# A change to a kernel

A Trainium2 kernel in raw Bass. Each change is traced through the code before it is run; then its result is given, and at the end why.

## The inputs

From the reference program:

~~~python
kernel_name = 'mk_gnn_resnorm_d4_gnn_r32_eda0b3'
~~~

The reference program's inputs, by name, type and shape:

~~~text
x: float32 [3125, 64]
src: int32 [100000]
dst: int32 [100000]
edge_attr_16: float32 [100000, 16]
edge_attr_64: float32 [100000, 64]
edge_attr_9: float32 [100000, 9]
edge_type_64: int32 [100000]
edge_weight1: float32 [100000, 1]
L0_gnn_W_l: float32 [64, 64]
L0_gnn_b_l: float32 [64]
L0_gnn_W_r: float32 [64, 64]
L0_gnn_b_r: float32 [64]
L0_gnn_W_e: float32 [16, 64]
L0_gnn_att: float32 [4, 16]
L0_gnn_bias: float32 [64]
L0_gnn_gamma: float32 [64]
L0_gnn_beta: float32 [64]
L1_gnn_Wq: float32 [64, 128]
L1_gnn_Cqk: float32 [64, 9, 128]
L1_gnn_Cv: float32 [64, 9, 128]
L1_gnn_k_w1: float32 [64, 64]
L1_gnn_k_b1: float32 [64]
L1_gnn_k_w2: float32 [64, 128]
L1_gnn_k_b2: float32 [128]
L1_gnn_v_w1: float32 [64, 64]
L1_gnn_v_b1: float32 [64]
L1_gnn_v_w2: float32 [64, 128]
L1_gnn_v_b2: float32 [128]
L1_gnn_W_out: float32 [128, 64]
L1_gnn_W_self: float32 [64, 64]
L1_gnn_gamma: float32 [64]
L1_gnn_beta: float32 [64]
L2_gnn_Wq: float32 [64, 64]
L2_gnn_bq: float32 [64]
L2_gnn_Wk: float32 [64, 64]
L2_gnn_bk: float32 [64]
L2_gnn_Wv: float32 [64, 64]
L2_gnn_bv: float32 [64]
L2_gnn_Wo: float32 [64, 64]
L2_gnn_bo: float32 [64]
L2_gnn_Wf: float32 [64, 64]
L2_gnn_bf: float32 [64]
L2_gnn_gamma: float32 [64]
L2_gnn_beta: float32 [64]
L3_gnn_basis: float32 [64, 64, 64]
L3_gnn_comp: float32 [64, 64]
L3_gnn_bias: float32 [64]
L3_gnn_res_w: float32 [64, 64]
L3_gnn_res_b: float32 [64]
L3_gnn_gamma: float32 [64]
L3_gnn_beta: float32 [64]
~~~

## The kernel

This version passes the check below. Parts that the changes do not touch are left out, as marked.

~~~python
import concourse.bass as bass
from concourse import mybir
from contextlib import ExitStack
F32 = mybir.dt.float32
I32 = mybir.dt.int32
BF16 = mybir.dt.bfloat16
F32R = mybir.dt.float32r
ALU = mybir.AluOpType
ACT = mybir.ActivationFunctionType
AX = mybir.AxisListType
NODES, EDGES, D = 3125, 100000, 64
P = 128
# ... lines 13 to 16 left out
J = 784
NCH = J // C
EPAD = P * J
RELS = 64
SH = 9
# ... lines 22 to 27 left out
assert NP * K == NODES and NCH % 2 == 0 and EPAD >= EDGES
# ... lines 29 to 39 left out
def graph_kernel(nc, x, dst_shifted, src, ea16, ea64t, ea9, etype, ew, w64, we, cfix, w2, b1, b2, wout, vecs, basis,
# ... lines 41 to 60 left out
    with top:
# ... lines 62 to 88 left out
        def phase_semaphore(name):
            sem = nc.alloc_semaphore(unique(name))
# ... lines 91 to 105 left out
            def wait(self, back=0):
                self.eng.wait_ge(self.sem, self.base + (self.n - back))
# ... lines 108 to 110 left out
        def chunks(eng, step, peeled=2):
            for t in range(peeled):
                step(t, t // 2, t % 2, t == 0, False)
            with eng.Fori(peeled // 2, NCH // 2 - 1) as n:
                step(n * 2, n, 0, False, False)
                step(n * 2 + 1, n, 1, False, False)
            step(NCH - 2, NCH // 2 - 1, 0, False, False)
            step(NCH - 1, NCH // 2 - 1, 1, False, True)
        def wait(eng, sem, value):
            if not isinstance(value, int) or value > 0:
                eng.wait_ge(sem, value)
                if eng is nc.sync and not isinstance(value, int):
                    eng.sem_inc(parked, 1)
# ... lines 124 to 133 left out
        with ExitStack() as ctx:
# ... lines 135 to 156 left out
            with nc.Block() as block:
# ... lines 158 to 213 left out
                def _(v):
# ... lines 215 to 223 left out
                    for half in range(2):
                        ks = slice(13 * half, 13 * half + 13)
# ... lines 226 to 485 left out
        def before(n, b):
            return n - (1 - b)
        class Edges:
# ... lines 489 to 579 left out
            def gathers(self, pool):
                def step(t, n, b, first, last):
# ... lines 582 to 585 left out
                    for c in range(C):
                        for g, (tab, _, which) in enumerate(self.tables):
                            pool.indirect_dma_start(
                                out=self.G[g][b][:, c, :], out_offset=None, in_=tab,
                                in_offset=bass.IndirectOffsetOnAxis(ap=self.IDX[which][b][:, c:c + 1], axis=0),
# ... lines 591 to 692 left out
            def drain_stores(self, act):
                for b in range(2):
                    wait(act, self.stored[b], NCH // 2 * 16)
        def edges_0(src_ap):
            with ExitStack() as ctx:
# ... lines 698 to 703 left out
                WKV = e.pair("WKV", [P, C, 256])
# ... lines 705 to 720 left out
                with nc.Block() as block:
                    @block.sync
                    def _(sp):
# ... lines 724 to 738 left out
                        def store_weights(t, n, b):
                            wait(sp, wkv_out, t * 4 + 4)
                            sp.dma_start(row_view(wkv_tab, t), WKV[b][:, :, :]).then_inc(wkv_stored[b], 16)
# ... lines 742 to 755 left out
                        for b in range(2):
                            store_weights(NCH - 2 + b, NCH // 2 - 1, b)
                        for b in range(2):
                            wait(sp, wkv_stored[b], NCH // 2 * 16)
                        wait(sp, spread_q_zeroed, NCH * 16)
# ... lines 761 to 812 left out
                    def _(act):
# ... lines 814 to 828 left out
                        def take_weights(t, n, b, early):
                            if not early:
                                wait(act, wkv_stored[b], n * 16)
                            for cc in range(4):
                                wait(act, wkv_done, t * 4 + (cc + 1))
                                nc.scalar.activation(WKV[b][:, 2 * cc:2 * cc + 2, :].rearrange("p c n -> p (c n)"),
# ... lines 835 to 969 left out
        def edges_1(src_ap):
            with ExitStack() as ctx:
                e = Edges(ctx, 1, [(x1_tab, 64, "src")], {"src": src_ap})
                S9, WKV = e.pair("S9", [P, C, SH + 1]), e.pair("WKV", [P, C, 256])
# ... lines 974 to 982 left out
                RW = e.pair("RW", [P, C, 256])
# ... lines 984 to 986 left out
                COLS = [e.bank(f"COLS{i}") for i in range(4)]
                xs_ready, staged, evacuated, split = (e.sem("xs_ready"), e.sem("staged"), e.sem("evacuated"),
                                                      e.sem("split"))
                col_done, col_used = e.sem("col_done"), e.sem("col_used")
# ... lines 991 to 997 left out
                with nc.Block() as block:
                    @block.sync
                    def _(sp):
# ... lines 1001 to 1005 left out
                        def step(t, n, b, first, last):
# ... lines 1007 to 1009 left out
                            if not first:
                                wait(sp, col_used, t * 4 - 4)
                            sp.dma_start(WKV[b][:, :, :], row_view(wkv_tab, t)).then_inc(wkv_in[b], 16)
# ... lines 1013 to 1018 left out
                    def _(pool):
# ... lines 1020 to 1024 left out
                        def ask(t, n, b):
                            wait(pool, wkv_in[b], (n + 1) * 16)
                            wait(pool, q_expanded, t + 1)
                            nc.gpsimd.tensor_tensor(WKV[b][:, :, 0:128], WKV[b][:, :, 0:128], Q[b][:, :, :], ALU.mult)\
                              .then_inc(asked, 1)
                        def messages(t, n, b):
                            wait(pool, e.exps_ready, t + 1)
                            wait(pool, col_used, t * 4 + 4)
                            wait(pool, e.scanned, t)
                            nc.gpsimd.tensor_tensor(
                                e.MSG[:, 0:128, 1:1 + C].rearrange("p (h c) j -> p h c j", c=CH),
                                RW[b][:, :, 128:256].rearrange("p j (h c) -> p h c j", c=CH),
                                e.EX[b][:, 1, :, :].unsqueeze(2).to_broadcast([P, 8, CH, C]), ALU.mult)\
                              .then_inc(weighted, 1)
                        def step(t, n, b, first, last):
# ... lines 1040 to 1055 left out
                            if not first:
                                ask(t - 1, before(n, b), 1 - b)
                        chunks(pool, step, 4)
                        messages(NCH - 4, NCH // 2 - 2, 0)
                        ask(NCH - 1, NCH // 2 - 1, 1)
                        for t in range(NCH - 3, NCH):
                            messages(t, t // 2, t % 2)
                    @block.tensor
                    def _(pe):
# ... lines 1065 to 1082 left out
                        def column(t, b, h, c, first):
                            which = 2 * h + c // 2
                            if c == 0:
                                wait(pe, evacuated, t * 10 + (5 * h + WHOLE))
                            if c % 2 == 0 and not first:
                                wait(pe, col_used, t * 4 + (which - 3))
                            edges_ = slice(c * P, (c + 1) * P)
                            acc = COLS[which][:, (c % 2) * 256:(c % 2 + 1) * 256]
# ... lines 1091 to 1093 left out
                                wait(pe, split, (t * 2 + (h + 1)) * (5 - WHOLE))
                            for k in range(5 - WHOLE):
                                hi = XHI[h][:, k, edges_]
                                nc.tensor.matmul(acc, hi, CHI[:, k, :], start=(WHOLE + k == 0), stop=False)
                                last = nc.tensor.matmul(acc, hi, CLO[:, k, :], start=False, stop=(k == 4 - WHOLE))
                                if k < 4 - WHOLE:
                                    nc.tensor.matmul(acc, XLO[h][:, k, edges_], CHI[:, k, :], start=False,
                                                     stop=False)
                            if c % 2 == 1:
                                last.then_inc(col_done, 1)
                        def half_step(t, b, h, first, column_before):
                            wait(pe, xs_ready, t * 2 + (h + 1))
                            turn(t, b, h, 0, first)
                            turn(t, b, h, 1, first)
                            column_before(0)
                            turn(t, b, h, 2, first)
                            turn(t, b, h, 3, first)
                            column_before(1)
                            turn(t, b, h, 4, first)
                            column_before(2)
                            column_before(3)
                        def step(t, n, b, first, last):
                            if first:
                                half_step(0, 0, 0, True, lambda c: None)
                            else:
                                half_step(t, b, 0, False,
                                          lambda c: column(t - 1, 1 - b, 1, c, isinstance(t, int) and t == 1))
                            half_step(t, b, 1, first, lambda c: column(t, b, 0, c, first))
                        chunks(pe, step)
                        for c in range(4):
                            column(NCH - 1, 1, 1, c, False)
                    @block.scalar
                    def _(act):
                        wait(act, e.ready, e.N_READY)
                        def evacuate(t, b, h, first):
                            if not first:
                                wait(act, col_done, t * 4 - (2 if h == 0 else 0))
                            for k in range(5):
                                wait(act, staged, t * 10 + (5 * h + k + 1))
                                nc.scalar.activation(XF[h][:, k, :] if k < WHOLE else XHI[h][:, k - WHOLE, :],
                                                     RING[ring(h, k, b)][:, :], ACT.Copy).then_inc(evacuated, 1)
                        def step(t, n, b, first, last):
                            evacuate(t, b, 0, first)
                            evacuate(t, b, 1, first)
                            if not isinstance(t, int) or t >= 2:
                                e.store_rows(act, t - 2, n - 1, b, isinstance(t, int) and t < 4)
                            if not first:
                                e.factors(act, t - 1, before(n, b), 1 - b, isinstance(t, int) and t == 1)
                        chunks(act, step, 4)
                        e.store_rows(act, NCH - 2, NCH // 2 - 1, 0, False)
                        e.factors(act, NCH - 1, NCH // 2 - 1, 1, False)
                        e.store_rows(act, NCH - 1, NCH // 2 - 1, 1, False)
                        e.drain_stores(act)
                    @block.vector
                    def _(v):
                        wait(v, e.ready, e.N_READY)
                        wait(v, w_in, 16 * 3)
                        nc.vector.tensor_copy(CHI[:, :, :], CF[:, WHOLE:5, :]).then_inc(rounded, 1)
                        wait(v, rounded, 1)
                        nc.vector.tensor_tensor(CLO[:, :, :], CF[:, WHOLE:5, :], CHI[:, :, :].bitcast(F32),
                                                ALU.subtract).then_inc(c_split, 1)
                        def outer(t, n, b, first, half):
                            if half == 0:
                                wait(v, e.rows_in[0][b], (n + 1) * (16 * C))
                                wait(v, e.attr_in[b], (n + 1) * 16)
                            if not first:
                                wait(v, staged, t * 10 - (5 if half == 0 else 0))
                            j = slice(4 * half, 4 * half + 4)
                            nc.vector.tensor_tensor(
                                XS[:, j, :, :],
                                e.G[0][b][:, j, :].unsqueeze(2).to_broadcast([P, 4, SH + 1, 64]),
                                S9[b][:, j, :].unsqueeze(3).to_broadcast([P, 4, SH + 1, 64]), ALU.mult)\
                              .then_inc(xs_ready, 1)
                        def lows(t, b, h, first):
                            if not first:
                                wait(v, col_done, t * 4 - (2 if h == 0 else 0))
                            for k in range(WHOLE, 5):
                                rows = slice(0, P) if k < 4 else slice(64, P)
                                hi = XHI[h][rows, k - WHOLE, :]
                                wait(v, evacuated, t * 10 + (5 * h + k + 1))
# ... lines 1174 to 1188 stand in the diff
                                wait(v, first_q_in, 16)
                            wait(v, q_in[b], (n + 1) * 16)
                            wait(v, here, t * 2 + 2)
                            row = FIRST_Q[:, :] if first else Q[1 - b][:, C - 1, :]
                            for j in range(C):
                                ins = nc.vector.scalar_tensor_tensor(out=Q[b][:, j, :], in0=row,
                                                                     scalar=SAME_HERE[b][:, j:j + 1],
                                                                     in1=Q[b][:, j, :], op0=ALU.mult, op1=ALU.add)
                                row = Q[b][:, j, :]
                                if j < C - 1:
                                    st.then(ins)
                            ins.then_inc(q_expanded, 1)
                        def logits(t, n, b, first):
                            st = Steps(v, e.a_steps, t * 6)
                            wait(v, col_used, (t + 1) * 4)
                            if not first:
                                wait(v, e.args_ready, t)
                            e.breaks(st, t)
                            st.do(nc.vector.tensor_reduce(e.LG[:, :, 1:1 + C].rearrange("p h j -> p j h"),
                                                          RW[b][:, :, 0:128].rearrange("p j (h c) -> p j h c", c=CH),
                                                          AX.X, ALU.add))
                            e.maxima(v, st, t, n, b, first)
                            assert st.n == 6, st.n
                        def sums(t, n, b, first):
                            st = Steps(v, e.b_steps, t * 2)
                            wait(v, e.decays_ready, t * 2 + 2)
                            wait(v, e.scanned, t)
                            st.do(nc.vector.tensor_copy(e.MSG[:, 128:136, 1:1 + C], e.EX[b][:, 1, :, :]))
                            st.do(nc.vector.tensor_copy(e.MSG[:, :, 0:1], SC[1 - b][:, :, C:C + 1]))
                            wait(v, weighted, t + 1)
                            st.wait()
                            if not first:
                                wait(v, e.copied_out, (t - 1) * 2)
                            flat = lambda ap: ap.rearrange("p r j -> p (r j)")
                            nc.vector.tensor_tensor_scan(flat(SC[b][:, :, :]), flat(e.DEC[b][:, :, :]),
                                                         flat(e.MSG[:, :, :]), 0.0, ALU.mult, ALU.add)\
                                .then_inc(e.scanned, 1)
                            wait(v, e.scanned, t + 1)
                        def step(t, n, b, first, last):
                            if first:
# ... lines 1229 to 1251 stand in the diff
            H, R, WD = HEADS[layer], SUMS[layer], ROW[layer]
            FE = H * CH
            has_weights = R > FE
            groups = H // 4
            GR = 64 + 4 * has_weights
            with ExitStack() as ctx:
                def s(name):
                    return phase_semaphore(name)
                def bank(name):
                    return ctx.enter_context(nc.psum_tensor(unique(name), [P, 512], F32))
                GN = sb("GN", [P, K, WD], F32, ctx)
                GC = sb("GC", [P, K, WD], F32, ctx)
                MX = sb("MX", [P, K, H], F32, ctx)
                Y = sb("Y", [P, K, 64], F32, ctx)
                SQ = sb("SQ", [P, K, 64], F32, ctx)
                AT = sb("AT", [P, K * P], F32, ctx)
                LROW = sb("LROW", [P, 3, GR], F32, ctx)
                CT = sb("CT", [P, 3, P], F32, ctx)
                CW = sb("CW", [P, 5, P], F32, ctx)
                CS = sb("CS", [P, 2, 1 + P], F32, ctx)
                CROW = sb("CROW", [P, WD], F32, ctx)
                SM = sb("SM", [P, 8, 64], F32, ctx)
                SN = sb("SN", [P, 6, K], F32, ctx)
                TP = [bank("TP0"), bank("TP1")]
                CP, CB, PB = bank("CP"), bank("CB"), bank("PB")
                PO = [bank("PO0"), bank("PO1")]
                dve, carried = s("dve"), s("carried")
                rows_in, carry_in, stored = s("rows_in"), s("carry_in"), s("stored")
                c_rows, c_tp, c_arg, c_exp, c_sum, c_back, c_row = (s("c_rows"), s("c_tp"), s("c_arg"), s("c_exp"),
                                                                    s("c_sum"), s("c_back"), s("c_row"))
                merge_arg, merge_exp, agg_ready, agg_t, agg_c, agg_mm, agg_add = (
                    s("merge_arg"), s("merge_exp"), s("agg_ready"), s("agg_t"), s("agg_c"), s("agg_mm"), s("agg_add"))
                bn_part, bn_sum, bn_var, bn_sd = s("bn_part"), s("bn_sum"), s("bn_var"), s("bn_sd")
                ln_var, ln_sd, gelu_in, gelu_out, done = s("ln_var"), s("ln_sd"), s("gelu_in"), s("gelu_out"), s("done")
                tab = carry_tabs[layer]
                project_agg = layer in (1, 2)
                units = GROUPS
                N = slice(0, NP)
                with nc.Block() as block:
                    @block.gpsimd
                    def _(pool):
                        for k in range(K):
                            pool.indirect_dma_start(
                                out=GN[N, k, :], out_offset=None, in_=scan_tabs[layer],
                                in_offset=bass.IndirectOffsetOnAxis(ap=END_AT[N, k:k + 1], axis=0),
                            ).then_inc(rows_in, 16)
                            if k == 12:
                                pool.wait_ge(carries_nulled, 16 * 4)
                                pool.wait_ge(c_row, groups)
                                pool.indirect_dma_start(
                                    out=tab, in_=CROW[:, :], in_offset=None,
                                    out_offset=bass.IndirectOffsetOnAxis(ap=CARRY_AT[:, 0:1], axis=0),
                                    bounds_check=NPAD - 1, oob_is_err=False).then_inc(carried, 16)
                    @block.sync
                    def _(sp):
                        sp.wait_ge(carried, 16)
                        sp.dma_start(GC[:, :, :], tab.rearrange("(p k) f -> p k f", k=K)).then_inc(carry_in, 16)
                        if layer == 3:
                            sp.wait_ge(done, 1)
                            sp.dma_start(out.rearrange("(p k) f -> p k f", k=K), X[N, :, :]).then_inc(stored, 16)
                            sp.wait_ge(stored, 16)
                    @block.tensor
                    def _(pe):
                        for g in range(groups):
                            pe.wait_ge(c_rows, g + 1)
                            for n in range(3):
                                last = nc.tensor.transpose(CP[0:GR, n * P:(n + 1) * P], LROW[:, n, :], IDENT[:, :])
                            last.then_inc(c_tp, 1)
                            pe.wait_ge(c_sum, g + 1)
                            nc.tensor.transpose(CB[:, 0:GR], CS[0:GR, 0, 0:P], IDENT[0:GR, 0:GR]).then_inc(c_back, 1)
                            nc.tensor.transpose(CB[:, P:P + GR], CS[0:GR, 1, 0:P], IDENT[0:GR, 0:GR])\
                              .then_inc(c_back, 1)
                        if project_agg:
                            weights = WO_T[:, :] if layer == 1 else wcol("Wo")
                            pe.wait_ge(agg_ready, 1)
                            for u, (k0, m) in enumerate(units):
                                if u >= 2:
                                    pe.wait_ge(agg_c, u - 1)
                                for c in range(m):
                                    last = nc.tensor.transpose(TP[u % 2][0:FE, c * P:c * P + NP],
# ... lines 1332 to 1527 left out
def kernel(**inputs):
# ... lines 1529 to 1539 left out
    arrays = {
# ... lines 1541 to 1544 left out
        "ea64t": padded(a["edge_attr_64"], EPAD).reshape(P, NCH, C // 2, 2, 64).transpose(1, 3, 4, 2, 0)
                 .reshape(NCH, P, 4 * P),
# ... lines 1547 to 1571 left out
~~~

## The check

Each version is built for the chip and then run in the instruction-level simulator with its race detector on. The run must end, and the outputs must be finite and agree with the reference within bounds. A version can fail by a data race, a semaphore race, a deadlock, NaN or inf, wrong values, a read of memory that it has not written, or a refusal by the build. The simulator fills memory that was never written with NaN and refuses most reads of bytes that still belong to an earlier tile.

## Change 1, to the kernel above

~~~diff
--- before.py
+++ after.py
@@ -1174,15 +1174,14 @@
                                 nc.vector.tensor_tensor(XLO[h][:, k - WHOLE, :] if k < 4 else hi,
                                                         RING[ring(h, k, b)][rows, :], hi.bitcast(F32),
                                                         ALU.subtract).then_inc(split, 1)
-                        def products(t, n, b, half):
-                            if half == 0:
+                        def product(t, n, b, which):
+                            if which == 0:
                                 wait(v, asked, t + 1)
-                            for which in (2 * half, 2 * half + 1):
-                                two = slice(2 * which, 2 * which + 2)
-                                wait(v, col_done, t * 4 + (which + 1))
-                                nc.vector.tensor_tensor(RW[b][:, two, :],
-                                                        COLS[which][:, :].rearrange("p (c n) -> p c n", c=2),
-                                                        WKV[b][:, two, :], ALU.mult).then_inc(col_used, 1)
+                            two = slice(2 * which, 2 * which + 2)
+                            wait(v, col_done, t * 4 + (which + 1))
+                            nc.vector.tensor_tensor(RW[b][:, two, :],
+                                                    COLS[which][:, :].rearrange("p (c n) -> p c n", c=2),
+                                                    WKV[b][:, two, :], ALU.mult).then_inc(col_used, 1)
                         def expand_q(t, n, b, first):
                             st = Steps(v, q_steps, t * (C - 1))
                             if first:
@@ -1229,23 +1228,28 @@
                                 for half in range(2):
                                     outer(0, 0, 0, True, half)
                                 expand_q(0, 0, 0, True)
+                            lows(t, b, 0, first)
+                            if not first:
+                                product(t - 1, before(n, b), 1 - b, 2)
                             if not last:
                                 outer(t + 1, n + b, 1 - b, False, 0)
-                            lows(t, b, 0, first)
-                            if not first:
-                                products(t - 1, before(n, b), 1 - b, 1)
+                            if not first:
+                                product(t - 1, before(n, b), 1 - b, 3)
                                 logits(t - 1, before(n, b), 1 - b, isinstance(t, int) and t == 1)
+                            if not last:
+                                expand_q(t + 1, n + b, 1 - b, False)
+                            lows(t, b, 1, first)
                             if not isinstance(t, int) or t >= 2:
                                 sums(t - 2, n - 1, b, isinstance(t, int) and t == 2)
+                            product(t, n, b, 0)
                             if not last:
-                                expand_q(t + 1, n + b, 1 - b, False)
                                 outer(t + 1, n + b, 1 - b, False, 1)
-                            lows(t, b, 1, first)
-                            products(t, n, b, 0)
+                            product(t, n, b, 1)
                         chunks(v, step, 4)
                         end = NCH - 1
                         sums(end - 1, NCH // 2 - 1, 0, False)
-                        products(end, NCH // 2 - 1, 1, 1)
+                        product(end, NCH // 2 - 1, 1, 2)
+                        product(end, NCH // 2 - 1, 1, 3)
                         logits(end, NCH // 2 - 1, 1, False)
                         sums(end, NCH // 2 - 1, 1, False)
         def finish_layer(layer):
~~~

### Trace

**Step 1. The hunks.** Hunk 1 turns `products(t, n, b, half)`, a loop over two COLS banks, into `product(t, n, b, which)`, one bank per call. It touches `RW[b]`, `COLS[which]`, `WKV[b]`, `asked`, `col_done`, `col_used`. Hunk 2 reorders the vector step: `lows(t,0)`, product(t-1,2), `outer(t+1,0)`, product(t-1,3), `logits(t-1)`, `expand_q(t+1)`, `lows(t,1)`, `sums(t-2)`, product(t,0), `outer(t+1,1)`, product(t,1). The tail calls product(end,2) and product(end,3) singly. No buffer, bank, shape or semaphore is added.

**Step 2. Counts in `product`.** Each call waits `col_done, t * 4 + (which + 1)` and increments `col_used` once. Calls still run 0, 1, 2, 3 for each chunk: 0 and 1 in step t, 2 and 3 in step t+1, ahead of product(t+1,0). So product(t,which) still leaves `col_used` at 4t+which+1. The wait on `asked` is made at which 0, and later calls on the same queue follow it. Operands are unchanged: one PSUM input, `COLS`, and one SBUF input. The last chunk gets 0 and 1 in its step and 2 and 3 in the tail, so all four occur once.

**Step 3. First trip, t=0.** Vector issues outer(0,0), outer(0,1), expand_q(0), then `lows(0,0)`. Could it starve? It waits `evacuated` up to 5. PE runs `half_step(0,0,0,True,...)` with empty columns after `xs_ready` 1, so five turns stage, and ACT evacuates with no `col_done` wait. outer(1,0) then waits `staged` 10-5=5, which is met. No product runs. expand_q(1) follows, and lows(0,1) waits `evacuated` 10. PE's second half needs `xs_ready` 2 (done) and, for column(0,0,0), `split` 5-WHOLE from lows(0,0) (done). product(0,0) needs `col_done` 1 and `asked` 1. outer(1,1) needs `staged` 10. product(0,1) needs `col_done` 2, whose columns c2 and c3 follow turn 4 and need no `col_used`, as `first` is set. The trip ends.

**Step 4. Middle trip, t=6, first half.** Does lows(6,0) now wait on something that outer(7,0) used to supply? It wants `col_done` 22 and `evacuated` 65. PE step 6 needs `xs_ready` 13 from vector step 5. Its interleaved column(5,1,c) needs `split` 12*(5-WHOLE) from lows(5,1) in step 5, and `col_used` 19 and 20 from product(4,2) and product(4,3), also step 5. Nothing from chunk 7 is wanted. product(5,2) needs `col_done` 23, incremented after c1, before turn 4. outer(7,0) needs `staged` 65, from turn 4. product(5,3) needs `col_done` 24, from c3. The sequence follows PE's own order.

**Step 5. Middle trip, second half.** lows(6,1) needs `col_done` 24 and `evacuated` 70. ACT evacuates half 1 before `store_rows(t-2)`, so it does not need sums(4), now later. ACT's preceding step ended with store_rows(3) and factors(4); sums(3) and logits(4) were in vector step 5. PE's half 1 waits `xs_ready` 14 (outer(6,1), step 5), `split` 13*(5-WHOLE) (lows(6,0)), and `col_used` 21 and 22 (product(5,0) and product(5,1), step 5). The turn's RING waits are left out; lows(6,1) itself now comes earlier than outer(7,1), which strengthens any such order.

**Step 6. expand_q(7) ahead of sums(4).** Its waits are `q_in`, `here` and its own steps. Q's refill line and the writer of `SAME_HERE` are left out. The printed Pool tail, `messages(NCH - 4, ...)`, `ask(NCH - 1, ...)`, indicates that Pool step s does messages(s-4) before ask(s-1). Before ask(6), in its step 7, Pool needs messages(3): `exps_ready` 4, `col_used` 16 and `scanned` 3, all past. SP's WKV load for chunk 7 waits `col_used` 24, reached by product(5,3) ahead of expand_q(7). No printed line ties it to sums(4).

The first instruction reads `Q[1 - b][:, C - 1, :]`, written by expand_q(6). Between them stands `wait(v, col_used, (t + 1) * 4)` in logits(5), for 24, incremented by a later vector instruction on a FIFO queue. At t=0 lows(0,0) and outer(1,0) lie between, merely swapped. The Trainium skill's VectorE page measured that one intervening VectorE op removes the stale read.

**Step 7. product(6,0) ahead of outer(7,1).** This is the new wait edge: `xs_ready` 16 now comes after `asked` 7. Does ask(6) need outer(7,1)? Its printed waits are `wkv_in` 4 transfers, for which SP waited `col_used` 20, and `q_expanded` 7, from expand_q(6) in vector step 5. Pool's gather lines in that step are left out. outer(7,0) has already waited for chunk 7's rows, and gathering 8 into the pair would need only outer(6,1). A cycle would need a gather two chunks ahead, which no printed line shows.

**Step 8. RW reuse.** product(6,0) overwrites `RW[0]`, read by messages(4) on Pool and logits(4) on vector. sums(4) precedes it and holds `wait(v, weighted, t + 1)`, that is 5, incremented by messages(4). That order was kept. product(5,2) and product(5,3) write `RW[1]`; sums(3) in step 5 covered messages(3). logits(5) waits `col_used` 24 before its read.

Can messages(4) finish before sums(4) waits for it? It lies in Pool step 8, after ask(6), and needs `exps_ready` 5 and `scanned` 4, both from step 5 work. It lies before ask(7), so `q_expanded` 8 is not needed and is available anyway.

**Step 9. Orders that others may have leaned on.** `XS` halves: outer(7,0) still waits `staged` 65 and outer(7,1) `staged` 70, so PE has read each half. COLS: column(7,0,0) waits `col_used` 25, exactly product(6,0), which has read bank 0. Bank 2 is read by product(5,2) and rewritten by column(6,1) after `col_used` 23. PE and vector therefore never share a COLS bank at one time; PSUM's page asks for that order by bank. WKV for chunk 8 waits `col_used` 28, all four products of chunk 6. MSG: messages wait `scanned`. `q_expanded` and `split` no longer imply sums(t-2) done, but ask and column touch only WKV, Q, COLS, XF, XHI/XLO, CF, CHI and CLO, none of which sums uses.

**Step 10. Last trips.** In the Fori body n+b gives chunk t+1's pair index, as before. At NCH-1 no outer or expand_q runs. The tail does sums(end-1), whose messages(NCH-2) needs `exps_ready` NCH-1 from factors(NCH-2). ACT reaches it after store_rows(NCH-3), with sums(end-2) done in the step. product(end,2) and product(end,3) then meet PE's final columns, whose `col_used` thresholds, 4(NCH-1)-1 and 4(NCH-1), are met by chunk NCH-2.

**Step 11. Weighing.** No cycle, lost order or changed arithmetic follows from the printed lines. The riskiest new access is product(t,0) writing `RW[b]` and waiting on `asked` ahead of outer(t+1,1); `wait(v, weighted, t + 1)` in sums(t-2) closes the data side, and `q_expanded` from the prior step closes the wait side. The remaining risk is a hidden Pool or SP wait making a deadlock. The forecast is a pass.

Verdict before the run: it passes the check (chance of passing: 88 in 100).

### Result

The version passed the check. It also gave the right result on a Trainium2 chip.

## Why change 1 passed

A near version failed with a data race:

~~~text
RaceCondition: Single-core race (core 0)
WRITE(RW0) without proper synchronization with prior op READ(RW0) which is Pool instruction #975, but this WRITE is only synchronized with Pool instructions through #968.
Prior Instruction I-2543 :  PL TensorTensor wait:S[scanned_2]>=R[Pool_tmp_2535] out=[dt.float32@MSG_2_set+1:[[1224, 128], [9, 128], [1, 8]]] in=[dt.float32@RW0_set+128:[[2048, 128], [1, 128], [256, 8]], dt.float32@EX0_2_set+64:[[128, 128], [8, 8], [0, 16], [1, 8]]] op=AluOpType.mult  update:S[weighted]++1
[cut]
~~~

From that version to this one:

~~~diff
--- before.py
+++ after.py
@@ -1240,10 +1240,10 @@
                                 expand_q(t + 1, n + b, 1 - b, False)
                             lows(t, b, 1, first)
+                            if not isinstance(t, int) or t >= 2:
+                                sums(t - 2, n - 1, b, isinstance(t, int) and t == 2)
                             product(t, n, b, 0)
                             if not last:
                                 outer(t + 1, n + b, 1 - b, False, 1)
                             product(t, n, b, 1)
-                            if not isinstance(t, int) or t >= 2:
-                                sums(t - 2, n - 1, b, isinstance(t, int) and t == 2)
                         chunks(v, step, 4)
                         end = NCH - 1
~~~

The easiest place to break was reuse of `RW[b]`. `product(t, n, b, 0)` overwrites the buffer from which Pool's `messages(t-2)` reads `RW[b][:, :, 128:256]`. Its own waits are `asked` at t+1 and `col_done`. By the Pool tail, `ask(t)` sits in Pool step t+1 and `messages(t-2)` in step t+2, so `asked` does not cover that read.

The cover is in `sums(t-2)`: `wait(v, weighted, t + 1)`, which for that call asks for t-1, the count left by `messages(t-2)`. This version keeps `sums` ahead of `product(t, n, b, 0)`, as the passing kernel kept it ahead of `products(t, n, b, 0)`.

The near version put `sums` after `product(t, n, b, 1)`. Its message names a WRITE of RW0 against Pool #975, which reads RW0 at offset 128 and updates `weighted`: a `messages` call. The write was ordered only through Pool #968. The writer is cut, and #968 is likely the `ask` met through `asked`; the chunk is not printed. The rule, that a write needs an order after an earlier read on another engine, comes from the message.

The other moves held in the run: `col_used` still counts 4t+which+1, and `asked` now precedes `outer(t+1, ..., 1)` without a cycle.

The trace in hindsight. The forecast was right. Step 8 decided it: `messages(4)` lies after `ask(6)` in Pool order, so only `weighted` 5 in `sums(4)` protects `RW[0]` from `product(6,0)`. The near version's message bears this out. Steps 4 to 10 recount correctly, including `xs_ready` 16, `asked` 7 and `col_used` 25.



Steps 6 and 7 rested on left-out lines: the writer of `SAME_HERE`, the refill of Q and Pool's gathers. Step 5 left the RING waits open, and step 8 passed over the hidden Pool lines ahead of `messages(4)`. The simulator run settles that none of these deadlocks or races in this version; the separate chip run shows a right result there.

To carry over. When vector work on a double-buffered tile is reordered, find for each overwrite the wait that covers the other engine's last read two chunks back, and check that the block holding that wait still comes first. A wait on an earlier instruction of that engine, such as `asked` here, does not cover a later read.
